# A change to a kernel

A Trainium2 kernel in raw Bass. Each change is traced through the code before it is run; then its result is given, and at the end why.

## The reference

~~~python
import numpy as np
import jax
import jax.numpy as jnp
def _softmax(x, axis=-1):
    return jax.nn.softmax(x, axis=axis)
def _gelu(x):
    return jax.nn.gelu(x, approximate=True)
def _silu(x):
    return jax.nn.silu(x)
def _sigmoid(x):
    return jax.nn.sigmoid(x)
def _layernorm(x, axis=-1, eps=1e-05):
    m = jnp.mean(x, axis=axis, keepdims=True)
    v = jnp.var(x, axis=axis, keepdims=True)
    return (x - m) / jnp.sqrt(v + eps)
def _scatter_add(tgt, idx, src, axis=0):
    return tgt.at[idx].add(src)
def _segment_sum(src, seg, n):
    return jax.ops.segment_sum(src, seg, n)
kernel_name = 'mk_decoder_postln_d1_seqx_r4_70ca60'
def setup_inputs(seed: int=0):
    np.random.seed(seed)
    _w = jnp.asarray
    def _rec_inputs():
        import jax
        import jax.numpy as jnp
        _rk = jax.random.key(seed)
        x = 7.22e-05 + 1 * jax.random.normal(jax.random.fold_in(_rk, 1), (64, 256, 256), jnp.float32)
        _lenS = 256 - jax.random.randint(jax.random.fold_in(_rk, 7), (64,), 0, max(1, 256 // 4) + 1, jnp.int32)
        _lenS2 = 77 - jax.random.randint(jax.random.fold_in(_rk, 8), (64,), 0, max(1, 77 // 4) + 1, jnp.int32)
        _ctx_1024P = jax.random.normal(jax.random.fold_in(_rk, 11), (64, 16, 256), jnp.float32)
        _ctx_1024c = jax.random.dirichlet(jax.random.fold_in(_rk, 511), 0.3 * jnp.ones((16,), jnp.float32), (64, 77))
        _ctx_1024t = jnp.einsum('bsk,bkd->bsd', _ctx_1024c, _ctx_1024P)
        _ctx_1024t = _ctx_1024t * jax.lax.rsqrt(jnp.mean(jnp.square(_ctx_1024t)) + 1e-12) * 0.953939
        ctx_1024 = 4.13588e-05 + 0.999923 * (_ctx_1024t + 0.3 * jax.random.normal(jax.random.fold_in(_rk, 611), (64, 77, 256), jnp.float32))
        return (x, ctx_1024)
    x, ctx_1024 = _rec_inputs()
    def _L0_attn_setup():
        import jax, jax.numpy as jnp
        import numpy as np
        N_HEAD = 16
        key = jax.random.key(seed)
        ks = jax.random.split(key, 9)
        B, S, E = (2, 512, 256)
        sd = 1.0 / np.sqrt(E)
        inp = {'x': jax.random.normal(ks[0], (B, S, E), dtype=jnp.float32), 'Wq': jax.random.normal(ks[1], (E, E), dtype=jnp.float32) * sd, 'bq': jnp.zeros((E,), dtype=jnp.float32), 'Wk': jax.random.normal(ks[2], (E, E), dtype=jnp.float32) * sd, 'bk': jnp.zeros((E,), dtype=jnp.float32), 'Wv': jax.random.normal(ks[3], (E, E), dtype=jnp.float32) * sd, 'bv': jnp.zeros((E,), dtype=jnp.float32), 'Wp': jax.random.normal(ks[4], (E, E), dtype=jnp.float32) * sd, 'bp': jnp.zeros((E,), dtype=jnp.float32)}
        return inp
    _L0_attn_all = _L0_attn_setup()
    _L0_attn_in = {k: v for k, v in _L0_attn_all.items() if k in ('Wq', 'bq', 'Wk', 'bk', 'Wv', 'bv', 'Wp', 'bp')}
    del _L0_attn_all
    def _L0_xattn_setup():
        import jax, jax.numpy as jnp
        import numpy as np
        NEG_INF = 1000000000.0
        key = jax.random.key(seed)
        kq, kv = jax.random.split(key)
        B, T, D = (4, 512, 256)
        query = jax.random.normal(kq, (B, T, D), dtype=jnp.float32)
        value = jax.random.normal(kv, (B, T, D), dtype=jnp.float32)
        return {'query': query, 'value': value}
    _L0_xattn_all = _L0_xattn_setup()
    _L0_xattn_in = {k: v for k, v in _L0_xattn_all.items() if k in ()}
    del _L0_xattn_all
    def _L0_ffn_setup():
        import jax, jax.numpy as jnp
        import numpy as np
        EPS = 1e-05
        @jax.custom_vjp
        def ste_quantize(w):
            scale = jnp.maximum(jnp.mean(jnp.abs(w)), EPS)
            return jnp.clip(jnp.round(w / scale), -1.0, 1.0)
        def _ste_fwd(w):
            return (ste_quantize(w), None)
        def _ste_bwd(_, g):
            return (g,)
        ste_quantize.defvjp(_ste_fwd, _ste_bwd)
        key = jax.random.key(seed)
        k1, k2 = jax.random.split(key)
        x = jax.random.normal(k1, (8, 2048, 256), dtype=jnp.float32)
        weight = jax.random.normal(k2, (256, 256), dtype=jnp.float32) * 0.02
        return {'x': x, 'weight': weight}
    _L0_ffn_all = _L0_ffn_setup()
    _L0_ffn_in = {k: v for k, v in _L0_ffn_all.items() if k in ('weight',)}
    del _L0_ffn_all
    return {'x': x, 'ctx_1024': ctx_1024, 'L0_attn_Wq': _L0_attn_in['Wq'], 'L0_attn_bq': _L0_attn_in['bq'], 'L0_attn_Wk': _L0_attn_in['Wk'], 'L0_attn_bk': _L0_attn_in['bk'], 'L0_attn_Wv': _L0_attn_in['Wv'], 'L0_attn_bv': _L0_attn_in['bv'], 'L0_attn_Wp': _L0_attn_in['Wp'], 'L0_attn_bp': _L0_attn_in['bp'], 'L0_ffn_weight': _L0_ffn_in['weight']}
def reference(x, ctx_1024, L0_attn_Wq, L0_attn_bq, L0_attn_Wk, L0_attn_bk, L0_attn_Wv, L0_attn_bv, L0_attn_Wp, L0_attn_bp, L0_ffn_weight):
    import jax
    import jax.numpy as jnp
    def _L0_attn_ref(x, Wq, bq, Wk, bk, Wv, bv, Wp, bp):
        import jax, jax.numpy as jnp
        import numpy as np
        N_HEAD = 16
        B, S, E = x.shape
        H = N_HEAD
        D = E // H
        def split(h):
            return h.reshape(B, S, H, D).transpose(0, 2, 1, 3)
        q = split(x @ Wq.T + bq)
        k = split(x @ Wk.T + bk)
        v = split(x @ Wv.T + bv)
        scale = 1.0 / jnp.sqrt(jnp.asarray(D, dtype=x.dtype))
        attn = jnp.einsum('bhsd,bhtd->bhst', q, k) * scale
        causal = jnp.tril(jnp.ones((S, S), dtype=bool))
        attn = jnp.where(causal[None, None], attn, jnp.asarray(-jnp.inf, dtype=attn.dtype))
        attn = jax.nn.softmax(attn, axis=-1)
        y = jnp.einsum('bhst,bhtd->bhsd', attn, v)
        y = y.transpose(0, 2, 1, 3).reshape(B, S, E)
        return y @ Wp.T + bp
    def _L0_xattn_ref(query, value):
        import jax, jax.numpy as jnp
        import numpy as np
        NEG_INF = 1000000000.0
        k = value
        scores = jnp.einsum('bqd,bkd->bqk', query, k)
        Tq, Tv = (scores.shape[-2], scores.shape[-1])
        causal_mask = jnp.tril(jnp.ones((Tq, Tv), dtype=bool))
        scores = scores - NEG_INF * (~causal_mask).astype(scores.dtype)
        weights = jax.nn.softmax(scores, axis=-1)
        result = jnp.einsum('bqv,bvd->bqd', weights, value)
        return result
    def _L0_ffn_ref(x, weight):
        import jax, jax.numpy as jnp
        import numpy as np
        EPS = 1e-05
        @jax.custom_vjp
        def ste_quantize(w):
            scale = jnp.maximum(jnp.mean(jnp.abs(w)), EPS)
            return jnp.clip(jnp.round(w / scale), -1.0, 1.0)
        def _ste_fwd(w):
            return (ste_quantize(w), None)
        def _ste_bwd(_, g):
            return (g,)
        ste_quantize.defvjp(_ste_fwd, _ste_bwd)
        w_ternary = ste_quantize(weight)
        scale = jnp.maximum(jnp.mean(jnp.abs(weight)), EPS)
        return jnp.einsum('bsi,oi->bso', x, w_ternary * scale)
    x = _layernorm(x + _L0_attn_ref(x, L0_attn_Wq, L0_attn_bq, L0_attn_Wk, L0_attn_bk, L0_attn_Wv, L0_attn_bv, L0_attn_Wp, L0_attn_bp), axis=-1)
    x = _layernorm(x + _L0_xattn_ref(x, ctx_1024), axis=-1)
    x = _layernorm(x + _L0_ffn_ref(x, L0_ffn_weight), axis=-1)
    return x
_drawn_inputs = setup_inputs
def setup_inputs(seed=0):
    import zlib
    import numpy as np
    out = dict(_drawn_inputs(seed))
    spreads = {'L0_attn_bq': (0.0, 0.1),
     'L0_attn_bk': (0.0, 0.1),
     'L0_attn_bv': (0.0, 0.1),
     'L0_attn_bp': (0.0, 0.1)}
    factors = {}
    for name, (base, spread) in spreads.items():
        noise = np.random.default_rng([zlib.crc32(name.encode()), seed]).standard_normal(out[name].shape)
        drawn = base * np.exp(spread * noise) if base else spread * noise
        out[name] = jnp.asarray(drawn.astype(out[name].dtype))
    for name, factor in factors.items():
        out[name] = (out[name] * factor).astype(out[name].dtype)
    return out
~~~

## The kernel

This version passes the check below. Parts that the changes do not touch are left out, as marked.

~~~python
from contextlib import ExitStack
import concourse.bass as bass
from concourse import mybir
F32 = mybir.dt.float32
F32R = mybir.dt.float32r
BF16 = mybir.dt.bfloat16
ALU = mybir.AluOpType
ACT = mybir.ActivationFunctionType
AX = mybir.AxisListType
P = 128
HEADS = 16
DH = 16
QUADS = 4
PB = 2
SLOTS = 24
HW = 32
NPARTS = 6
KROWS = NPARTS * DH
LEAD = 10
NEG = -1.0e30
EPS = 1e-5
def decoder_layer(nc, x, ctx_in, wq, bq, wk, bk, wv, bv, wp, bp, wf, out):
    B, S, E = x.shape
    C = ctx_in.shape[1]
    NP = B // PB
    T = S // P
    KT = PB * T
    EC = E // P
    TOK = PB * S
    CP = 80
    SCALE = float(DH) ** -0.5
# ... lines 32 to 35 left out
    with ExitStack() as ctx:
        def sb(name, shape, dt=F32):
            return ctx.enter_context(nc.sbuf_tensor(name, shape, dt))
        def bank(name):
            return ctx.enter_context(nc.psum_tensor(name, [P, 512], F32))
        class Signal:
            def __init__(self, name, per, step=1):
                self.sem = ctx.enter_context(nc.semaphore(name))
                self.per, self.step = per, step
            def value(self, pair, k):
                return pair * (self.per * self.step) + k * self.step
        def need(eng, signal, pair, k):
            v = signal.value(pair, k)
            if isinstance(v, int) and v <= 0:
                return
            eng.wait_ge(signal.sem, v)
        def need_apart(eng, signal, pair, k):
            v = signal.value(pair, k)
            if isinstance(v, int):
                return need(eng, signal, pair, k)
            v = eng.to_reg(v)
            eng.wait_ge(cst, CONSTANTS)
            eng.wait_ge(signal.sem, v)
        ps_av, ps_head = bank("ps_av"), bank("ps_head")
        ps_tail, ps_max, ps_st = ([bank(f"{n}{i}") for i in range(2)] for n in ("ps_tail", "ps_max", "ps_st"))
        ident = sb("ident", [P, P])
        ident_b = sb("ident_b", [P, P], BF16)
        causal_b = sb("causal_b", [P, 4, P], BF16)
        xmask = sb("xmask", [P, KT, C])
        neg_half = sb("neg_half", [P, KT])
        ones = sb("ones", [P, P])
        zeros = sb("zeros", [P, PB * T * 4])
        w_raw = sb("w_raw", [P, 5, EC, E])
        wT_hi = [sb(f"wT_hi{i}", [P, EC, E], F32R) for i in range(4)]
# ... lines 70 to 83 left out
        rest = sb("rest", [P, 2, TOK])
        stack = [sb(f"stack{i}", [P, HEADS, TOK], BF16) for i in range(2)]
        v_ext = sb("v_ext", [P, KT, HEADS, HW])
        rowmax = sb("rowmax", [P, 2, PB, T, 4])
        rowmax2 = sb("rowmax2", [P, 2, PB, 4])
        negmax = sb("negmax", [P, PB, T, 2, 4], BF16)
        negmax_t = sb("negmax_t", [8, TOK], BF16)
        probs = sb("probs", [P, 2, 6, 512])
        xres = sb("xres", [P, KT, E])
        ctx_sb = sb("ctx_sb", [C, PB, E])
        ctxT = sb("ctxT", [P, PB * EC, CP])
        y_sb = sb("y_sb", [P, QUADS, PB, S])
        rden = sb("rden", [P, KT, HEADS])
# ... lines 97 to 119 left out
        W_IN = 16 * 9
        w_in = Signal("w_in", 1, W_IN)
        x_in = Signal("x_in", 1, 16)
        xres_in = Signal("xres_in", 1, 16)
        ctx_landed = Signal("ctx_landed", 1, 16)
        stack_in = [[Signal(f"{n}_stack_in{q}", 4, 16) for n in "qk"] for q in range(QUADS)]
        mrow_in = [Signal(f"mrow_in{q}", 1, 16) for q in range(QUADS)]
        out_done = [Signal(f"out_done{b}", 1, 16) for b in range(PB)]
        mm_xT, mm_qk, mm_v = Signal("mm_xT", 2), Signal("mm_qk", 4), Signal("mm_v", 2)
        mm_mT, mm_ctxT = Signal("mm_mT", 4), Signal("mm_ctxT", 1)
        mm_max, mm_st, mm_av = Signal("mm_max", SLOTS), Signal("mm_st", SLOTS), Signal("mm_av", 8)
        mm_y, mm_ynT, mm_proj = Signal("mm_y", 4), Signal("mm_ynT", 2), Signal("mm_proj", 2)
        mm_h1T, mm_sc, mm_pT = Signal("mm_h1T", 2), Signal("mm_sc", 1), Signal("mm_pT", 1)
        mm_xav, mm_h2T, mm_ffn = Signal("mm_xav", 2), Signal("mm_h2T", 2), Signal("mm_ffn", 2)
        xT_hi_ok, qk_hi_ok, v_ok = Signal("xT_hi_ok", 2), Signal("qk_hi_ok", 4), Signal("v_ok", 2)
# ... lines 135 to 145 left out
        neghi_ok, negmax_ok = Signal("neghi_ok", 4), Signal("negmax_ok", 4)
        sel_ok, low_ok, xres_ok = Signal("sel_ok", SLOTS), Signal("low_ok", 4), Signal("xres_ok", 1)
        rstd_ok, shift_ok = Signal("rstd_ok", 3), Signal("shift_ok", 3)
        cst = ctx.enter_context(nc.semaphore("cst"))
        CONSTANTS = 10 + KT
        vcst = ctx.enter_context(nc.semaphore("vcst"))
        prep_mm = ctx.enter_context(nc.semaphore("prep_mm"))
        prep_hi = ctx.enter_context(nc.semaphore("prep_hi"))
        prep_lo = ctx.enter_context(nc.semaphore("prep_lo"))
        block = ctx.enter_context(nc.Block())
        def run(eng, iteration):
            iteration(-1, load=True, head=True)
            iteration(0, load=True, head=True, main=True)
            iteration(1, load=True, head=True, main=True, tail=True)
            iteration(2, load=True, head=True, main=True, tail=True, late=True)
            with eng.Fori(3, NP - 2) as p:
                iteration(p, load=True, head=True, main=True, tail=True, late=True)
            iteration(NP - 2, head=True, main=True, tail=True, late=True)
            iteration(NP - 1, main=True, tail=True, late=True)
            iteration(NP, tail=True, late=True)
            iteration(NP + 1, late=True)
        def max_unit(p, s, main, head):
            if s + LEAD < SLOTS:
                return (p, s + LEAD) if main else None
            return (p + 1, s + LEAD - SLOTS) if head else None
        MT_SLOT = {21: 0, 3: 1, 9: 2, 15: 3}
        STACK_SLOT = {0: ((3, 1),), 3: ((3, 0),), 9: ((0, 0),), 11: ((0, 1),),
                      14: ((1, 0),), 16: ((1, 1),), 19: ((2, 0),), 21: ((2, 1),)}
        X_SLOT, RES_SLOT, BIAS_SLOT = 4, 2, 3
        XT_SLOT, XT_HI_SLOT, XT_LO_SLOT = {3: 0, 4: 1}, {3.5: 0, 4: 1}, {3.5: 0, 4: 1}
        QK_SLOT = {5: (0, 0), 7.5: (0, 1), 14.5: (1, 0), 16: (1, 1)}
        QK_HI_SLOT = {5: (0, 0), 7.5: (0, 1), 14.5: (1, 0), 16: (1, 1)}
        QK_REST_SLOT = {5.5: (0, 0), 8: (0, 1), 14.5: (1, 0), 16.5: (1, 1)}
        QK_MID_SLOT = {6.5: (0, 0), 8.5: (0, 1), 16: (1, 0), 18.5: (1, 1)}
        QK_LOW_SLOT = {7: (0, 0), 10: (0, 1), 17: (1, 0), 20: (1, 1)}
        V_SLOT, V_READ_SLOT = {0: 0, 1.5: 1}, {0: 0, 2.5: 1}
        HEADS_SLOT, DIVIDE_SLOT = {6: (0, 1), 8: (2, 3)}, {6.5: (0, 1), 8.5: (2, 3)}
        YNT_SLOT, YNT_HI_SLOT, YNT_LO_SLOT = 10.5, 10.5, 10.5
        PROJ_SLOT, PROJ_READ_SLOT = {12: 0, 13: 1}, {12: 0, 13: 1}
        CTXT_SLOT, CTXT_READ_SLOT = 13, 13.5
        STATS_SLOT, POW_SLOT = {13.5: 0, 22: 1, 28.5: 2}, {14: 0, 24: 1, 29: 2}
        NORM_SLOT = {14: (0, 0), 15: (0, 1), 24.5: (1, 0), 25: (1, 1), 30.5: (2, 0), 36.5: (2, 1)}
        H1T_SLOT, H1T_READ_SLOT = 16.5, 16.5
        SCORE_SLOT, SCORE_MAX_SLOT, SOFTMAX_SLOT = 18, 18, 19.5
        PT_SLOT, PT_READ_SLOT, RSUM_SLOT = 20, 20.5, 21
        XAV_SLOT, XAV_READ_SLOT = 22, {22: (0, 1)}
        H2T_SLOT, H2T_HI_SLOT, H2T_LO_SLOT = 26.5, 26.5, 26.5
        FFN_SLOT, FFN_READ_SLOT = {28: 0, 28.5: 1}, {28: 0, 28.5: 1}
        STORE_SLOT = 39
        def stages(p, s, tail, late):
            return [(p - 2, s + SLOTS)] * late + [(p - 1, s)] * tail
        HI, HI_COPIES = (0, 2), (slice(1, 3), slice(3, 5))
        MID, MIDS, LOW = (3, 0), (slice(3, 6, 2), slice(0, 6, 5)), (4, 1)
        @block.sync
        def _(sp):
            sp.dma_start(xt[:, :, :], x_tiles[:, 0:KT, :]).then_inc(x_in.sem, 16)
            for i, w in enumerate((wq, wk, wv, wp, wf)):
                sp.dma_start(w_raw[:, i], w.rearrange("(c p) e -> p c e", p=P)).then_inc(w_in.sem, 16)
            with nc.allow_non_contiguous_dma(reason="biases by partition"):
                for i, b in enumerate((bq, bk)):
                    sp.dma_start(bqk[:, i, :], b.rearrange("(c p) -> p c", p=P)).then_inc(w_in.sem, 16)
                sp.dma_start(bv_col[:, :], bv.rearrange("(c p) -> p c", p=P)).then_inc(w_in.sem, 16)
            sp.dma_start(bp_row[:, :], bp.rearrange("(a e) -> a e", a=1)).then_inc(w_in.sem, 16)
            def copy_stack(q, i, pair):
                c = q // 2
                need_apart(sp, copies_ok, pair, 2 * c + i + 1)
                need_apart(sp, low_ok, pair, 2 * c + i + 1)
                need_apart(sp, mm_st, pair - 1, 6 * q + 6)
                for j in range(4):
                    h = 4 * q + j
                    r = h % 8
                    sp.dma_start(stack[i][0:KROWS, h, :], parts[i][DH * r:DH * r + DH, c, :, :])\
                        .then_inc(stack_in[q][i].sem, 16)
            def iteration(p, load=False, head=False, main=False, tail=False, late=False):
                for s in range(SLOTS):
                    if s == X_SLOT and load:
                        need_apart(sp, mm_xT, p + 1, 2)
                        sp.dma_start(xt[:, :, :], x_tiles[:, bass.ds((p + 2) * KT, KT), :])\
                            .then_inc(x_in.sem, 16)
                    if s == RES_SLOT and tail:
                        need_apart(sp, z_ok, p - 2, 2)
                        sp.dma_start(xres[:, :, :], x_tiles[:, bass.ds((p - 1) * KT, KT), :])\
                            .then_inc(xres_in.sem, 16)
                        need_apart(sp, mm_xav, p - 2, 2)
                        sp.dma_start(ctx_sb[:, :, :], ctx_rows[:, bass.ds((p - 1) * PB, PB), :])\
                            .then_inc(ctx_landed.sem, 16)
                    if s in MT_SLOT and (main if MT_SLOT[s] else head):
                        q, pair = MT_SLOT[s], p + (MT_SLOT[s] == 0)
                        need_apart(sp, mT_ok, pair, q + 1)
                        sp.dma_start(stack[0][KROWS:KROWS + 2, 4 * q:4 * q + 4, :], negmax_t[:, :])\
                            .then_inc(mrow_in[q].sem, 16)
                    for q, i in STACK_SLOT.get(s, ()):
                        if q == 3 and main:
                            copy_stack(q, i, p)
                        if q < 3 and head:
                            copy_stack(q, i, p + 1)
                    for pair, a in stages(p, s, tail, late):
                        if a == STORE_SLOT:
                            for b in range(PB):
                                need_apart(sp, norm_ok, pair, 5 + b)
                                sp.dma_start(out_tiles[:, bass.ds(pair * KT + T * b, T), :],
                                             o_sb[:, T * b:T * b + T, :]).then_inc(out_done[b].sem, 16)
            run(sp, iteration)
            for b in range(PB):
                sp.wait_ge(out_done[b].sem, 16 * NP)
        @block.gpsimd
        def _(pool):
            pool.memset(ident[:, :], 0.0).then_inc(cst, 1)
            pool.memset(ident_b[:, :], 0.0).then_inc(cst, 1)
            pool.memset(causal_b[:, :, :], 0.0).then_inc(cst, 1)
            pool.memset(xmask[:, :, :], 0.0).then_inc(cst, 1)
            pool.memset(neg_half[:, :], -0.5).then_inc(cst, 1)
            pool.memset(ones[:, :], 1.0).then_inc(cst, 1)
            pool.memset(zeros[:, :], 0.0).then_inc(cst, 1)
            pool.wait_ge(cst, 7)
            for m in (ident, ident_b):
                pool.affine_select(out=m[:, :], in_=m[:, :], compare_op=ALU.not_equal, fill=1.0, base=0,
                                   pattern=[[-1, P]], channel_multiplier=1).then_inc(cst, 1)
            pool.affine_select(out=causal_b[:, :, :], in_=causal_b[:, :, :], compare_op=ALU.is_ge, fill=NEG,
                               base=0, pattern=[[0, 4], [-1, P]], channel_multiplier=1).then_inc(cst, 1)
            for b in range(PB):
                for t in range(T):
                    k = T * b + t
                    pool.affine_select(out=xmask[:, k, :], in_=xmask[:, k, :], compare_op=ALU.is_ge,
                                       fill=-1.0e9, base=P * t, pattern=[[-1, C]],
                                       channel_multiplier=1).then_inc(cst, 1)
            def iteration(p, load=False, head=False, main=False, tail=False, late=False):
                for s in range(SLOTS):
                    if main:
# ... lines 275 to 279 left out
                        pool.affine_select(out=part, in_=part, compare_op=ALU.is_ge, fill=0.0, base=0,
                                           pattern=[[0, n], [1, P]], channel_multiplier=-1)\
                            .then_inc(sel_ok.sem, 1)
                    unit = max_unit(p, s, main, head)
                    if unit and unit[1] % 6 == 5:
                        pair, n = unit
                        q = n // 6
                        m = rowmax[:, q % 2]
                        need(pool, max2_ok, pair, q + 1)
                        need(pool, mm_mT, pair, q)
                        mx = m.rearrange("p b t j -> p (b t) j")
                        hi, lo = (negmax[:, :, :, i, :].rearrange("p b t j -> p (b t) j") for i in range(2))
                        pool.tensor_tensor(out=hi, in0=mx, in1=zeros[:, :].rearrange("p (k j) -> p k j", j=4),
                                           op=ALU.add).then_inc(neghi_ok.sem, 1)
                        need(pool, neghi_ok, pair, q + 1)
                        pool.tensor_tensor(out=lo, in0=mx, in1=hi, op=ALU.subtract).then_inc(negmax_ok.sem, 1)
                    if s == BIAS_SLOT and tail:
                        need(pool, xres_in, p - 1, 1)
                        if isinstance(p, int) and p == 1:
                            pool.wait_ge(prep_lo, 5)
                        pool.tensor_tensor(out=xres[:, :, :], in0=xres[:, :, :],
                                           in1=bias_bc[:, :].unsqueeze(1).to_broadcast([P, KT, E]),
# ... lines 302 to 320 left out
        def _(act):
            for i in range(5):
                act.wait_ge(prep_mm, i + 2)
                dst = wfT if i == 4 else wT_hi[i]
                act.activation(dst[:, :, :].rearrange("p c e -> p (c e)"), ps_tail[0][:, :] if i % 2 else ps_head[:, :],
                               ACT.Copy).then_inc(prep_hi, 1)
            def normalize(pair, ln, b, dst):
                need(act, shift_ok, pair, ln + 1)
                for k in (T * b, T * b + 1):
                    last = act.activation(dst[:, k, :], zs[ln % 2][:, k, :], ACT.Identity, bias=shift[:, k:k + 1],
                                          scale=rstd[:, k:k + 1])
                last.then_inc(norm_ok.sem, 1)
            def after_attention(pair, a):
                if a in NORM_SLOT:
                    ln, b = NORM_SLOT[a]
                    if ln == 2:
                        need(act, out_done[b], pair - 1, 1)
                    normalize(pair, ln, b, (h1, h2, o_sb)[ln])
                if a == YNT_HI_SLOT:
                    for c in range(EC):
                        need(act, mm_ynT, pair, c + 1)
                        act.activation(ynT_hi[:, c, :], ps_tail[c][:, :], ACT.Copy).then_inc(ynT_hi_ok.sem, 1)
                if a == CTXT_READ_SLOT:
                    need(act, mm_ctxT, pair, 1)
                    act.activation(ctxT[:, :, 0:C],
                                   ps_tail[0][:, 0:PB * EC * CP].rearrange("p (n c) -> p n c", c=CP)[:, :, 0:C],
                                   ACT.Copy).then_inc(ctxT_ok.sem, 1)
                if a == H1T_READ_SLOT:
                    for c in range(EC):
                        need(act, mm_h1T, pair, c + 1)
                        act.activation(h1T[:, c, :], ps_tail[c][:, :], ACT.Copy).then_inc(h1T_ok.sem, 1)
                if a == SOFTMAX_SLOT:
                    need(act, nmx_ok, pair, 1)
                    need(act, rsum_ok, pair - 1, 1)
                    for k in range(KT):
                        last = act.activation(p2[:, k, :], sc[:, k, :], ACT.Exp, bias=nmx[:, k:k + 1],
                                              accum_out=ssum[:, k:k + 1])
                    last.then_inc(p2_ok.sem, 1)
                if a == PT_READ_SLOT:
                    need(act, mm_pT, pair, 1)
                    act.activation(p2T[:, :], ps_tail[1][0:C, :], ACT.Copy).then_inc(p2T_ok.sem, 1)
                if a == H2T_HI_SLOT:
                    for c in range(EC):
                        need(act, mm_h2T, pair, c + 1)
                        act.activation(h2T_hi[:, c, :], ps_tail[c][:, :], ACT.Copy).then_inc(h2T_hi_ok.sem, 1)
            def iteration(p, load=False, head=False, main=False, tail=False, late=False):
                for s in range(SLOTS):
# ... lines 368 to 374 left out
                    if yq is not None and (tail if yq == 3 else main):
# ... lines 376 to 378 left out
                        act.activation(y_sb[:, yq, :, :].rearrange("p b s -> p (b s)"), ps_av[:, :],
                                       ACT.Copy).then_inc(y_ok.sem, 1)
                    if s in MT_SLOT and (main if MT_SLOT[s] else head):
                        q, pair = MT_SLOT[s], p + (MT_SLOT[s] == 0)
                        need(act, mm_mT, pair, q + 1)
                        need(act, mrow_in[(q - 1) % 4], pair - (q == 0), 1)
                        act.activation(negmax_t[:, :], ps_av[:, :].bitcast(BF16)[0:8, 0:TOK], ACT.Copy)\
                            .then_inc(mT_ok.sem, 1)
                    for t in (s, s + 0.5):
                        if t in QK_MID_SLOT and head:
# ... lines 389 to 391 left out
                            act.activation(parts[i][:, c, MIDS[i], :], rest[:, i:i + 1, :].to_broadcast([P, 2, TOK]),
                                           ACT.Copy).then_inc(mid_ok.sem, 1)
                        for pair, a in stages(p, t, tail, late):
                            after_attention(pair, a)
                        if t in XT_HI_SLOT and head:
                            c = XT_HI_SLOT[t]
                            need(act, mm_xT, p + 1, c + 1)
                            act.activation(xT_hi[:, c, :], ps_head[:, :], ACT.Copy).then_inc(xT_hi_ok.sem, 1)
                        if t in QK_HI_SLOT and head:
                            c, i = QK_HI_SLOT[t]
                            n = 2 * c + i + 1
                            need(act, mm_qk, p + 1, n)
                            for q in (2 * c, 2 * c + 1):
                                need(act, stack_in[q][i], p, 4)
                            act.activation(parts[i][:, c, HI[i], :], ps_head[:, :], ACT.Identity,
                                           bias=bqk[:, i, c:c + 1]).then_inc(qk_hi_ok.sem, 1)
                        if t in V_READ_SLOT and main:
# ... lines 409 to 411 left out
                            act.activation(v_ext[:, T * b:T * b + T, :, 0:DH].rearrange("p t h d -> p (t h) d"),
                                           ps_head[:, :].rearrange("p (n d) -> p n d", d=DH),
                                           ACT.Copy).then_inc(v_ok.sem, 1)
            run(act, iteration)
        @block.vector
        def _(dve):
            steps = [0]
            def step(ins):
                steps[0] += 1
                ins.then_inc(vcst, 1)
                dve.wait_ge(vcst, steps[0])
            dve.memset(v_ext[:, :, :, :], 0.0).then_inc(vcst, 1)
            dve.memset(stack[1][KROWS:KROWS + 2, :, :], 1.0).then_inc(vcst, 1)
            steps[0] = 2
            dve.wait_ge(vcst, 2)
            step(dve.memset(v_ext[:, :, :, DH:DH + 1], 1.0))
            dve.wait_ge(w_in.sem, W_IN)
            step(dve.tensor_reduce(wf_abs[:, :], w_raw[:, 4], axis=AX.XY, op=ALU.add,
# ... lines 430 to 445 left out
            dve.wait_ge(prep_mm, 7)
            dve.tensor_copy(bias_bc[:, :], ps_av[:, 0:E]).then_inc(prep_lo, 1)
            def statistics(pair, ln):
                for b in range(PB):
# ... lines 450 to 460 left out
            def after_attention(pair, a):
# ... lines 462 to 521 left out
                if a in STATS_SLOT:
                    statistics(pair, STATS_SLOT[a])
            def iteration(p, load=False, head=False, main=False, tail=False, late=False):
                for s in range(SLOTS):
                    unit = max_unit(p, s, main, head)
                    if unit:
# ... lines 528 to 532 left out
                        dve.tensor_reduce(rowmax2[:, q % 2, b, :] if u == 2 else rowmax[:, q % 2, b, u, :],
                                          ps_max[n % 2][:, :].rearrange("p (j c) -> p j c", c=P),
                                          axis=AX.X, op=ALU.max, negate=True).then_inc(max_ok.sem, 1)
                        if n % 6 == 5:
                            need(dve, max_ok, pair, n + 1)
# ... lines 538 to 562 left out
        def _(pe):
            def three_passes(dst, st_hi, st_lo, mv_hi, mv_lo, chunks):
                n = 0
                for c in range(chunks):
                    for a, m in ((st_hi, mv_hi), (st_hi, mv_lo), (st_lo, mv_hi)):
                        last = pe.matmul(dst, a(c), m(c), start=(n == 0), stop=(n == 3 * chunks - 1))
                        n += 1
                return last
            pe.wait_ge(cst, 9)
            pe.wait_ge(vcst, 4)
            pe.matmul(ps_av[:, 0:1], ones[:, :], wf_abs[:, :], start=True, stop=True).then_inc(prep_mm, 1)
            pe.wait_ge(w_in.sem, W_IN)
            def transpose_weights(i, src):
                dst = ps_tail[0] if i % 2 else ps_head
                for ci in range(EC):
                    for co in range(EC):
                        last = pe.transpose(dst[:, ci * E + co * P:ci * E + co * P + P],
                                            src[:, co, ci * P:(ci + 1) * P], ident[:, :])
                last.then_inc(prep_mm, 1)
            for i in range(4):
                if i >= 2:
                    pe.wait_ge(prep_lo, i - 1)
                transpose_weights(i, w_raw[:, i])
            pe.wait_ge(vcst, 12)
            pe.wait_ge(prep_lo, 4)
            transpose_weights(4, wf_q)
            n = 0
            for c in range(EC):
                for part in (wT_hi[3], wT_lo[3]):
                    pe.matmul(ps_av[:, 0:E], bv_bc[:, c, :], part[:, c, :].bitcast(F32), start=(n == 0), stop=False)
                    n += 1
            pe.matmul(ps_av[:, 0:E], ones[0:1, :], bp_row[:, :], start=False, stop=True).then_inc(prep_mm, 1)
            pe.wait_ge(prep_hi, 5)
            pe.wait_ge(prep_lo, 5)
            def after_attention(pair, a):
                if a in FFN_SLOT:
                    b = FFN_SLOT[a]
                    need(pe, h2T_lo_ok, pair, 2)
# ... lines 601 to 682 left out
            def iteration(p, load=False, head=False, main=False, tail=False, late=False):
                for s in range(SLOTS):
                    if main:
# ... lines 686 to 690 left out
                        for j in (range(4) if u == 2 else range(2 * u, 2 * u + 2)):
# ... lines 692 to 696 left out
                            last = pe.matmul(ps_st[s % 2][:, at:at + queries.stop - queries.start],
                                             stack[1][0:KROWS + 2, h, keys], stack[0][0:KROWS + 2, h, queries],
                                             start=True, stop=True)
                        last.then_inc(mm_st.sem, 1)
                    unit = max_unit(p, s, main, head)
                    if unit:
                        pair, n = unit
                        q, b, u = n // 6, n // 3 % 2, n % 3
                        if n % 6 == 0:
                            for i in range(2):
                                need(pe, stack_in[q][i], pair, 4)
                        need(pe, max_ok, pair, n - 1)
                        t0 = b * S
                        queries = slice(t0, t0 + P) if u == 0 else slice(t0 + P, t0 + S)
                        keys = slice(t0 + P, t0 + S) if u == 2 else slice(t0, t0 + P)
                        if u != 1:
                            pe.matmul(ps_max[n % 2][:, :], ident_b[:, :],
                                      causal_b[:, :, :].rearrange("p j c -> p (j c)"), start=True, stop=False)
                        for j in range(4):
                            h = 4 * q + j
                            last = pe.matmul(ps_max[n % 2][:, P * j:P * j + P], stack[0][0:KROWS, h, queries],
                                             stack[1][0:KROWS, h, keys], start=(u == 1), stop=(u == 1 or j == 3))
                        last.then_inc(mm_max.sem, 1)
                    av = {5: (0, 0), 8: (0, 1), 11: (1, 0), 14: (1, 1), 17: (2, 0), 20: (2, 1), 23: (3, 0),
                          2: (3, 1)}.get(s)
                    if av and (tail if s == 2 else main):
                        q, b = av
                        pair = p - (s == 2)
                        need(pe, sel_ok, pair, 6 * q + 3 * b + 3)
                        if q == 0:
                            need(pe, v_ok, pair, b + 1)
                        if b == 0:
                            need(pe, y_ok, pair, q)
                            if q < 3 or head:
                                need(pe, mT_ok, pair, q + 2)
                        for kb in range(T):
                            for j in range(4):
                                if kb == 0:
                                    pr = probs[:, q % 2, 3 * b + j // 2, S * (j % 2):S * (j % 2) + S]
                                else:
                                    pr = probs[:, q % 2, 3 * b + 2, P * j:P * j + P]
                                last = pe.matmul(ps_av[HW * j:HW * j + HW, b * S + kb * P:b * S + S],
                                                 v_ext[:, T * b + kb, 4 * q + j, :], pr,
                                                 start=(kb == 0), stop=(kb == 1), skip_group_check=True,
                                                 tile_position=(0, HW * j))
                        last.then_inc(mm_av.sem, 1)
                    if s in MT_SLOT and (main if MT_SLOT[s] else head):
                        q, pair = MT_SLOT[s], p + (MT_SLOT[s] == 0)
                        need(pe, negmax_ok, pair, q + 1)
                        need(pe, y_ok, pair, q - 1)
                        for b in range(PB):
                            for t in range(T):
                                at = (T * b + t) * P
                                last = pe.transpose(ps_av[:, :].bitcast(BF16)[0:8, at:at + P],
                                                    negmax[:, b, t, :, :].rearrange("p i j -> p (i j)"), ident_b[:, :])
                        last.then_inc(mm_mT.sem, 1)
                    for t in (s, s + 0.5):
                        for pair, a in stages(p, t, tail, late):
# ... lines 755 to 791 left out
_INS = ["x", "ctx_1024", "L0_attn_Wq", "L0_attn_bq", "L0_attn_Wk", "L0_attn_bk", "L0_attn_Wv", "L0_attn_bv",
        "L0_attn_Wp", "L0_attn_bp", "L0_ffn_weight"]
def kernel(**inputs):
# ... lines 795 to 800 left out
    for name in _INS:
        a = _np.ascontiguousarray(inputs[name])
        arrays[f"in_{name}"] = a
        args.append(nc.dram_tensor(f"in_{name}", a.shape, _mybir.dt.from_np(a.dtype), kind="ExternalInput").ap())
    shape = inputs["x"].shape
    args.append(nc.dram_tensor("out_0", shape, _mybir.dt.float32, kind="ExternalOutput").ap())
# ... lines 807 to 810 left out
~~~

## The check

Each version is built for the chip and then run in the instruction-level simulator with its race detector on. The run must end, and the outputs must be finite and agree with the reference within bounds. A version can fail by a data race, a semaphore race, a deadlock, NaN or inf, wrong values, a read of memory that it has not written, or a refusal by the build. The simulator fills memory that was never written with NaN and refuses most reads of bytes that still belong to an earlier tile. The race detector takes semaphore waits and drains, with what follows from them, as order. Queue order serves between TensorE's matmuls and transposes, except in the row-tile case below; on another engine it does not order a compute instruction's write after an earlier compute instruction's read, whatever the distance. It also counts as data races, when nothing orders them, two engines on one PSUM bank and 32-partition quadrant, reads included; two matmuls from different row tiles of one tiling mode into one bank and quadrant; and two Pool instructions in which different Q7 cores both read or both write the same 16 partitions, the cores being counted from each operand's start partition. A wait on an engine's compute instruction covers its earlier compute instructions. Most reads of SBUF or PSUM bytes last written under another tensor's name are refused, padding included.

## Change 1, to the kernel above

~~~diff
--- before.py
+++ after.py
@@ -17,8 +17,11 @@
 NPARTS = 6
 KROWS = NPARTS * DH
 LEAD = 10
-NEG = -1.0e30
 EPS = 1e-5
+LEVELS = 5
+MASK_LOW, MASK_HIGH = 1, 26
+KEY_EXP = [i * (MASK_HIGH - MASK_LOW) - 50 for i in range(LEVELS)]
+QUERY_EXP = [MASK_HIGH - KEY_EXP[0]] + [MASK_LOW - e for e in KEY_EXP[:-1]]
 def decoder_layer(nc, x, ctx_in, wq, bq, wk, bk, wv, bv, wp, bp, wf, out):
     B, S, E = x.shape
     C = ctx_in.shape[1]
@@ -60,7 +63,8 @@
         ps_tail, ps_max, ps_st = ([bank(f"{n}{i}") for i in range(2)] for n in ("ps_tail", "ps_max", "ps_st"))
         ident = sb("ident", [P, P])
         ident_b = sb("ident_b", [P, P], BF16)
-        causal_b = sb("causal_b", [P, 4, P], BF16)
+        mask_rows = [sb(f"mask_rows{i}", [P, P], BF16) for i in range(2)]
+        zero_rows = sb("zero_rows", [2 * 4, TOK], BF16)
         xmask = sb("xmask", [P, KT, C])
         neg_half = sb("neg_half", [P, KT])
         ones = sb("ones", [P, P])
@@ -86,8 +90,8 @@
         v_ext = sb("v_ext", [P, KT, HEADS, HW])
         rowmax = sb("rowmax", [P, 2, PB, T, 4])
         rowmax2 = sb("rowmax2", [P, 2, PB, 4])
-        negmax = sb("negmax", [P, PB, T, 2, 4], BF16)
-        negmax_t = sb("negmax_t", [8, TOK], BF16)
+        negmax = sb("negmax", [P, P], BF16)
+        negmax_t = sb("negmax_t", [2 * 4 * KT, P], BF16)
         probs = sb("probs", [P, 2, 6, 512])
         xres = sb("xres", [P, KT, E])
         ctx_sb = sb("ctx_sb", [C, PB, E])
@@ -122,7 +126,7 @@
         x_in = Signal("x_in", 1, 16)
         xres_in = Signal("xres_in", 1, 16)
         ctx_landed = Signal("ctx_landed", 1, 16)
-        stack_in = [[Signal(f"{n}_stack_in{q}", 4, 16) for n in "qk"] for q in range(QUADS)]
+        stack_in = [[Signal(f"{n}_stack_in{q}", 4 + (n == "q"), 16) for n in "qk"] for q in range(QUADS)]
         mrow_in = [Signal(f"mrow_in{q}", 1, 16) for q in range(QUADS)]
         out_done = [Signal(f"out_done{b}", 1, 16) for b in range(PB)]
         mm_xT, mm_qk, mm_v = Signal("mm_xT", 2), Signal("mm_qk", 4), Signal("mm_v", 2)
@@ -147,7 +151,8 @@
         sel_ok, low_ok, xres_ok = Signal("sel_ok", SLOTS), Signal("low_ok", 4), Signal("xres_ok", 1)
         rstd_ok, shift_ok = Signal("rstd_ok", 3), Signal("shift_ok", 3)
         cst = ctx.enter_context(nc.semaphore("cst"))
-        CONSTANTS = 10 + KT
+        CONSTANTS = 12 + 2 * LEVELS + KT
+        mask_in = ctx.enter_context(nc.semaphore("mask_in"))
         vcst = ctx.enter_context(nc.semaphore("vcst"))
         prep_mm = ctx.enter_context(nc.semaphore("prep_mm"))
         prep_hi = ctx.enter_context(nc.semaphore("prep_hi"))
@@ -169,7 +174,7 @@
                 return (p, s + LEAD) if main else None
             return (p + 1, s + LEAD - SLOTS) if head else None
         MT_SLOT = {21: 0, 3: 1, 9: 2, 15: 3}
-        STACK_SLOT = {0: ((3, 1),), 3: ((3, 0),), 9: ((0, 0),), 11: ((0, 1),),
+        STACK_SLOT = {0: ((3, 1),), 3: ((3, 0),), 8: ((0, 0),), 9: ((0, 1),),
                       14: ((1, 0),), 16: ((1, 1),), 19: ((2, 0),), 21: ((2, 1),)}
         X_SLOT, RES_SLOT, BIAS_SLOT = 4, 2, 3
         XT_SLOT, XT_HI_SLOT, XT_LO_SLOT = {3: 0, 4: 1}, {3.5: 0, 4: 1}, {3.5: 0, 4: 1}
@@ -177,7 +182,7 @@
         QK_HI_SLOT = {5: (0, 0), 7.5: (0, 1), 14.5: (1, 0), 16: (1, 1)}
         QK_REST_SLOT = {5.5: (0, 0), 8: (0, 1), 14.5: (1, 0), 16.5: (1, 1)}
         QK_MID_SLOT = {6.5: (0, 0), 8.5: (0, 1), 16: (1, 0), 18.5: (1, 1)}
-        QK_LOW_SLOT = {7: (0, 0), 10: (0, 1), 17: (1, 0), 20: (1, 1)}
+        QK_LOW_SLOT = {7: (0, 0), 9: (0, 1), 17: (1, 0), 20: (1, 1)}
         V_SLOT, V_READ_SLOT = {0: 0, 1.5: 1}, {0: 0, 2.5: 1}
         HEADS_SLOT, DIVIDE_SLOT = {6: (0, 1), 8: (2, 3)}, {6.5: (0, 1), 8.5: (2, 3)}
         YNT_SLOT, YNT_HI_SLOT, YNT_LO_SLOT = 10.5, 10.5, 10.5
@@ -206,11 +211,19 @@
                     sp.dma_start(bqk[:, i, :], b.rearrange("(c p) -> p c", p=P)).then_inc(w_in.sem, 16)
                 sp.dma_start(bv_col[:, :], bv.rearrange("(c p) -> p c", p=P)).then_inc(w_in.sem, 16)
             sp.dma_start(bp_row[:, :], bp.rearrange("(a e) -> a e", a=1)).then_inc(w_in.sem, 16)
+            sp.wait_ge(cst, CONSTANTS)
+            for i, first in enumerate((KROWS + 2, KROWS)):
+                sp.dma_start(stack[i][first:P, :, :].rearrange("p h (t c) -> p (h t) c", c=P),
+                             mask_rows[i][first:P, :].unsqueeze(1).to_broadcast([P - first, HEADS * KT, P]))\
+                    .then_inc(mask_in, 16)
             def copy_stack(q, i, pair):
                 c = q // 2
+                need_apart(sp, mm_st, pair - 1, 6 * q + 6)
+                if i == 0:
+                    sp.dma_start(stack[0][KROWS:KROWS + 2, 4 * q:4 * q + 4, :], zero_rows[:, :])\
+                        .then_inc(stack_in[q][0].sem, 16)
                 need_apart(sp, copies_ok, pair, 2 * c + i + 1)
                 need_apart(sp, low_ok, pair, 2 * c + i + 1)
-                need_apart(sp, mm_st, pair - 1, 6 * q + 6)
                 for j in range(4):
                     h = 4 * q + j
                     r = h % 8
@@ -252,17 +265,29 @@
         def _(pool):
             pool.memset(ident[:, :], 0.0).then_inc(cst, 1)
             pool.memset(ident_b[:, :], 0.0).then_inc(cst, 1)
-            pool.memset(causal_b[:, :, :], 0.0).then_inc(cst, 1)
             pool.memset(xmask[:, :, :], 0.0).then_inc(cst, 1)
             pool.memset(neg_half[:, :], -0.5).then_inc(cst, 1)
             pool.memset(ones[:, :], 1.0).then_inc(cst, 1)
             pool.memset(zeros[:, :], 0.0).then_inc(cst, 1)
-            pool.wait_ge(cst, 7)
+            pool.memset(zero_rows[:, :], 0.0).then_inc(cst, 1)
+            pool.memset(mask_rows[0][:, :], 0.0).then_inc(cst, 1)
+            pool.memset(mask_rows[1][:, :], 0.0).then_inc(cst, 1)
+            pool.wait_ge(cst, 9)
             for m in (ident, ident_b):
                 pool.affine_select(out=m[:, :], in_=m[:, :], compare_op=ALU.not_equal, fill=1.0, base=0,
                                    pattern=[[-1, P]], channel_multiplier=1).then_inc(cst, 1)
-            pool.affine_select(out=causal_b[:, :, :], in_=causal_b[:, :, :], compare_op=ALU.is_ge, fill=NEG,
-                               base=0, pattern=[[0, 4], [-1, P]], channel_multiplier=1).then_inc(cst, 1)
+            mq, mk = (m[KROWS:P, :] for m in mask_rows)
+            for i in range(LEVELS):
+                pool.wait_ge(cst, 11 + 2 * i)
+                pool.affine_select(out=mq, in_=mq, compare_op=ALU.is_ge, fill=-(2.0 ** QUERY_EXP[LEVELS - 1 - i]),
+                                   base=2 * LEVELS - (LEVELS - 1 - i), pattern=[[1, P]],
+                                   channel_multiplier=-LEVELS).then_inc(cst, 1)
+                pool.affine_select(out=mk, in_=mk, compare_op=ALU.not_equal, fill=2.0 ** KEY_EXP[i],
+                                   base=2 * LEVELS - i, pattern=[[1, P]],
+                                   channel_multiplier=-LEVELS).then_inc(cst, 1)
+            pool.wait_ge(cst, 11 + 2 * LEVELS)
+            pool.memset(mask_rows[1][KROWS:KROWS + 2, :], 1.0).then_inc(cst, 1)
+            pool.wait_ge(cst, 12 + 2 * LEVELS)
             for b in range(PB):
                 for t in range(T):
                     k = T * b + t
@@ -288,7 +313,8 @@
                         need(pool, max2_ok, pair, q + 1)
                         need(pool, mm_mT, pair, q)
                         mx = m.rearrange("p b t j -> p (b t) j")
-                        hi, lo = (negmax[:, :, :, i, :].rearrange("p b t j -> p (b t) j") for i in range(2))
+                        hi, lo = (negmax[:, 4 * KT * i:4 * KT * i + 4 * KT].rearrange("p (j k) -> p k j", k=KT)
+                                  for i in range(2))
                         pool.tensor_tensor(out=hi, in0=mx, in1=zeros[:, :].rearrange("p (k j) -> p k j", j=4),
                                            op=ALU.add).then_inc(neghi_ok.sem, 1)
                         need(pool, neghi_ok, pair, q + 1)
@@ -382,7 +408,7 @@
                         q, pair = MT_SLOT[s], p + (MT_SLOT[s] == 0)
                         need(act, mm_mT, pair, q + 1)
                         need(act, mrow_in[(q - 1) % 4], pair - (q == 0), 1)
-                        act.activation(negmax_t[:, :], ps_av[:, :].bitcast(BF16)[0:8, 0:TOK], ACT.Copy)\
+                        act.activation(negmax_t[:, :], ps_av[:, :].bitcast(BF16)[0:2 * 4 * KT, 0:P], ACT.Copy)\
                             .then_inc(mT_ok.sem, 1)
                     for t in (s, s + 0.5):
                         if t in QK_MID_SLOT and head:
@@ -402,7 +428,7 @@
                             n = 2 * c + i + 1
                             need(act, mm_qk, p + 1, n)
                             for q in (2 * c, 2 * c + 1):
-                                need(act, stack_in[q][i], p, 4)
+                                need(act, stack_in[q][i], p, stack_in[q][i].per)
                             act.activation(parts[i][:, c, HI[i], :], ps_head[:, :], ACT.Identity,
                                            bias=bqk[:, i, c:c + 1]).then_inc(qk_hi_ok.sem, 1)
                         if t in V_READ_SLOT and main:
@@ -421,7 +447,7 @@
                 ins.then_inc(vcst, 1)
                 dve.wait_ge(vcst, steps[0])
             dve.memset(v_ext[:, :, :, :], 0.0).then_inc(vcst, 1)
-            dve.memset(stack[1][KROWS:KROWS + 2, :, :], 1.0).then_inc(vcst, 1)
+            dve.memset(negmax[:, :], 0.0).then_inc(vcst, 1)
             steps[0] = 2
             dve.wait_ge(vcst, 2)
             step(dve.memset(v_ext[:, :, :, DH:DH + 1], 1.0))
@@ -568,7 +594,7 @@
                         last = pe.matmul(dst, a(c), m(c), start=(n == 0), stop=(n == 3 * chunks - 1))
                         n += 1
                 return last
-            pe.wait_ge(cst, 9)
+            pe.wait_ge(cst, 11)
             pe.wait_ge(vcst, 4)
             pe.matmul(ps_av[:, 0:1], ones[:, :], wf_abs[:, :], start=True, stop=True).then_inc(prep_mm, 1)
             pe.wait_ge(w_in.sem, W_IN)
@@ -594,6 +620,7 @@
             pe.matmul(ps_av[:, 0:E], ones[0:1, :], bp_row[:, :], start=False, stop=True).then_inc(prep_mm, 1)
             pe.wait_ge(prep_hi, 5)
             pe.wait_ge(prep_lo, 5)
+            pe.wait_ge(mask_in, 32)
             def after_attention(pair, a):
                 if a in FFN_SLOT:
                     b = FFN_SLOT[a]
@@ -704,51 +731,45 @@
                         q, b, u = n // 6, n // 3 % 2, n % 3
                         if n % 6 == 0:
                             for i in range(2):
-                                need(pe, stack_in[q][i], pair, 4)
+                                need(pe, stack_in[q][i], pair, stack_in[q][i].per)
                         need(pe, max_ok, pair, n - 1)
                         t0 = b * S
                         queries = slice(t0, t0 + P) if u == 0 else slice(t0 + P, t0 + S)
                         keys = slice(t0 + P, t0 + S) if u == 2 else slice(t0, t0 + P)
-                        if u != 1:
-                            pe.matmul(ps_max[n % 2][:, :], ident_b[:, :],
-                                      causal_b[:, :, :].rearrange("p j c -> p (j c)"), start=True, stop=False)
+                        depth = KROWS if u == 1 else P
                         for j in range(4):
                             h = 4 * q + j
-                            last = pe.matmul(ps_max[n % 2][:, P * j:P * j + P], stack[0][0:KROWS, h, queries],
-                                             stack[1][0:KROWS, h, keys], start=(u == 1), stop=(u == 1 or j == 3))
+                            last = pe.matmul(ps_max[n % 2][:, P * j:P * j + P], stack[0][0:depth, h, queries],
+                                             stack[1][0:depth, h, keys], start=True, stop=True)
                         last.then_inc(mm_max.sem, 1)
-                    av = {5: (0, 0), 8: (0, 1), 11: (1, 0), 14: (1, 1), 17: (2, 0), 20: (2, 1), 23: (3, 0),
-                          2: (3, 1)}.get(s)
+                    av = {8: (0, (0, 1)), 14: (1, (0, 1)), 20: (2, (0, 1)), 23: (3, (0,)), 2: (3, (1,))}.get(s)
                     if av and (tail if s == 2 else main):
-                        q, b = av
+                        q, batches = av
                         pair = p - (s == 2)
-                        need(pe, sel_ok, pair, 6 * q + 3 * b + 3)
+                        need(pe, sel_ok, pair, 6 * q + 3 * batches[-1] + 3)
                         if q == 0:
-                            need(pe, v_ok, pair, b + 1)
-                        if b == 0:
+                            need(pe, v_ok, pair, 2)
+                        if batches[0] == 0:
                             need(pe, y_ok, pair, q)
                             if q < 3 or head:
                                 need(pe, mT_ok, pair, q + 2)
-                        for kb in range(T):
-                            for j in range(4):
-                                if kb == 0:
-                                    pr = probs[:, q % 2, 3 * b + j // 2, S * (j % 2):S * (j % 2) + S]
-                                else:
-                                    pr = probs[:, q % 2, 3 * b + 2, P * j:P * j + P]
-                                last = pe.matmul(ps_av[HW * j:HW * j + HW, b * S + kb * P:b * S + S],
-                                                 v_ext[:, T * b + kb, 4 * q + j, :], pr,
-                                                 start=(kb == 0), stop=(kb == 1), skip_group_check=True,
-                                                 tile_position=(0, HW * j))
-                        last.then_inc(mm_av.sem, 1)
+                        for b in batches:
+                            for kb in range(T):
+                                for j in range(4):
+                                    if kb == 0:
+                                        pr = probs[:, q % 2, 3 * b + j // 2, S * (j % 2):S * (j % 2) + S]
+                                    else:
+                                        pr = probs[:, q % 2, 3 * b + 2, P * j:P * j + P]
+                                    last = pe.matmul(ps_av[HW * j:HW * j + HW, b * S + kb * P:b * S + S],
+                                                     v_ext[:, T * b + kb, 4 * q + j, :], pr,
+                                                     start=(kb == 0), stop=(kb == 1), skip_group_check=True,
+                                                     tile_position=(0, HW * j))
+                            last.then_inc(mm_av.sem, 1)
                     if s in MT_SLOT and (main if MT_SLOT[s] else head):
                         q, pair = MT_SLOT[s], p + (MT_SLOT[s] == 0)
                         need(pe, negmax_ok, pair, q + 1)
                         need(pe, y_ok, pair, q - 1)
-                        for b in range(PB):
-                            for t in range(T):
-                                at = (T * b + t) * P
-                                last = pe.transpose(ps_av[:, :].bitcast(BF16)[0:8, at:at + P],
-                                                    negmax[:, b, t, :, :].rearrange("p i j -> p (i j)"), ident_b[:, :])
+                        last = pe.transpose(ps_av[:, :].bitcast(BF16)[:, 0:P], negmax[:, :], ident_b[:, :])
                         last.then_inc(mm_mT.sem, 1)
                     for t in (s, s + 0.5):
                         for pair, a in stages(p, t, tail, late):
~~~

### Trace

1. Hunks in order.
- Constants: `NEG` goes; `LEVELS`=5, `KEY_EXP`, `QUERY_EXP` arrive.
- Buffers: `causal_b` becomes `mask_rows[2]` [128,128] bf16 and `zero_rows` [8,512]. `negmax` becomes [128,128], `negmax_t` [32,128].
- Semaphores: the q side of `stack_in` has 5 DMAs per pair; `CONSTANTS`=26; `mask_in` is new.
- Slots: copy (0,0) moves 9→8, copy (0,1) 11→9, low part (0,1) 10→9.
- Sync: two mask DMAs; a zero DMA in `copy_stack`; its `mm_st` wait comes first.
- Pool: mask construction and new `hi`/`lo` columns. Scalar: `negmax_t` read of 32 rows, `.per` in a wait. Vector: memset of `negmax` in place of `stack[1]` rows 96:98.
- Tensor: waits cst 11 and mask_in 32; maxima at depth 128 without the `ident_b` matmul; AV batches merged; one transpose per quad.

2. Mask values. `KEY_EXP` = [-50,-25,0,25,50]; `QUERY_EXP` = [76,51,26,1,-24]. In the slice from partition 96, let x be the row and m = 5(x-2). `mk` puts 2^KEY_EXP[i] where c = m+i. `mq` runs l = 4..0 and fills where c < m+l, so the smallest such l wins: c<m has l=0, c=m has l=1, c=m+3 has l=4, c=m+4 stays 0.
Query before the block: exponents 26..126, all masked. Query m+l-1 against key m+i: exponent 1+25(i-l+1). A future key gives at least 26, the diagonal 1, a past key at most -24. Each key sits in one row only, x=2..27, which covers 0..127. Rows 28..31 have zero keys. The largest magnitude, 2^126, is finite in fp32, and powers of two are exact in bf16.

3. Does the -2 on the diagonal spoil values? It enters only `ps_max`. The row maximum is at most 2 too low, and softmax does not depend on the shift when the same shift serves numerator and sum. `mm_st` reads `0:KROWS + 2`, so no mask row enters the scores. For query m+4 the diagonal gets 0 and later keys in other rows get 2^76·2^KEY_EXP ≥ 2^26, still masked. The values hold, given that channels count from the slice's first partition, which the base of `2 * LEVELS` assumes; the Trainium skill does not say.

4. Pool counts and cores. Memsets: ident, ident_b, xmask, neg_half, ones, zeros, zero_rows and two masks = 9, matching the wait. Identities bring 11. The loop waits 11,13,...,19 before each pair of selects; after it, 21, then the memset of ones gives 22, then four xmask selects give 26. Cores count from the operand's start: a slice at 96 is served by cores 0 and 1, a full operand by 6 and 7 there. The changes of start are fenced by the waits on 11 and on 22, and within the loop both selects start at 96. In-place rewrites are separated by the loop wait. Tensor's cst 11 covers ident, ident_b and ones.

5. Who writes stack rows 96..127? `stack[0][98:128]` and `stack[1][96:128]` come from the mask DMAs after cst 26. The view `p (h t) c` has steps 512 and 128 with four t, so it merges; 64 blocks match the broadcast source. Both increment mask_in and the only wait is the full 32. `stack[0][96:98]` gets zeros by DMA, counted in `stack_in[q][0]`; Tensor waits the full five, 80 per pair, before unit 0. No unwritten row is read at depth 128.

6. Can the zero DMA collide with the max rows there? For pair p+1 it follows `mm_st` of pair p, count 6q+6, the last score reader. The max-row DMA waits `mT_ok`, hence `mm_mT`, `negmax_ok`, `max2_ok`, the six maxima, and so the landed zeros. That chain closes both directions.

7. Semaphore question: scalar waits `stack_in[q][0]` of pair p at slot 5 for 80(p+1). The next pair's zero DMA for q=0 now needs only `mm_st` count 6, not `copies_ok`, so it may increment before that wait executes. But those score matmuls follow Tensor's wait on all five DMAs of pair p. The semaphore therefore already stands at 80(p+1) when the new DMA is issued; its increments cannot stand in for missing ones. At p=-1 the value is -80+80=0, skipped. The threshold has one set of producers. Detector strictness on this overlap is the residual doubt. Other waits on `stack_in`, if any, are in left-out lines.

8. `negmax`: hi occupies columns 0:16 as j*4+k, lo 16:32. Vector zeroes all 128 columns and waits vcst 2 before it can raise `max2_ok`, which Pool waits for. The transpose puts row i*16+j*4+k; the flattened DMA to [2,4,512] is i, j, k*128+c, which agrees. 32·128 = 2·4·512; the old [8,512] source also differed in rank from its destination. Pool's overwrite waits `mm_mT`.

9. The transpose now touches all four quadrants of `ps_av`. Slot 21 (next q=0) waits y_ok 4p+3, quad 2 evacuated; slot 3 waits the previous pair's four; slot 9 waits quad 0; slot 15 quad 1. AV of those quads was issued at 20, at 23 and 2, at 8 and at 14. So no live AV data lies in the bank. The next AV, at 8 (q=0), waits mT_ok 2; at 23 it waits mT_ok 5. Bank conflicts with scalar are closed by `need(pe, mT_ok, pair, q + 2)`. Output and input are both bf16, 128 by 128, even and aligned.

10. AV batches: slot 8 waits sel 6 and v_ok 2, raised from slots 5 and 2.5. `mm_av` still gets one increment per batch, eight per pair. Slot 23 waits sel 21; slot 2 has batches (1,) and waits sel 24. The start of b=1 clears bits after b=0 has finished both kb passes, so sums stand. Probability buffers are reused from slot 12 for quad 2, after 8. The later b=0 increment reaches no visible consumer before slot 8.

11. Maxima: four single matmuls with start=True on disjoint 128-column spans; clearing bits leaves data, as the Trainium skill's PSUM page says, and nothing accumulates. Depth 128 replaces the former identity matmul of the same depth.

12. Deadlock: copy (0,0) at 8 needs mid 6.5, low 7 and scores of slot 5. Copy (0,1) at 9 needs mid 8.5 and low 9. Sync's slot 9 transfer for q=2 needs maxima up to unit 17 at slot 7 and Tensor's transpose at 9. Tensor first needs q0 of the next pair at slot 14. Copy (3,1) at slot 0 needs slot 23 of the pair before. All point backwards; the bodies of the low part are left out.

13. SBUF per partition: -1024 +512 +1024 +192 -768 bytes, a slight decrease.

14. Forecast: no certain fault. The riskiest new access is the depth-128 read of `stack[0]` rows 96:98, closed by `need(pe, stack_in[q][i], pair, stack_in[q][i].per)`. The remaining doubt is the early zero DMA's increments of step 7. A pass is expected.

Verdict before the run: it passes the check (chance of passing: 80 in 100).

### Result

The version passed the check. It also gave the right result on a Trainium2 chip.

## Why change 1 passed

A near version produced NaN or inf:

~~~text
NonfiniteError: ps_max0 has 18800 nonfinite elements, 28.6865234375%
~~~

From that version to this one:

~~~diff
--- before.py
+++ after.py
@@ -20,7 +20,7 @@
 EPS = 1e-5
 LEVELS = 5
-MASK_LOW, MASK_HIGH = -16, 38
-KEY_EXP = [MASK_HIGH - 127 + i * (MASK_HIGH - MASK_LOW) for i in range(LEVELS)]
-QUERY_EXP = [127] + [MASK_LOW - e for e in KEY_EXP[:-1]]
+MASK_LOW, MASK_HIGH = 1, 26
+KEY_EXP = [i * (MASK_HIGH - MASK_LOW) - 50 for i in range(LEVELS)]
+QUERY_EXP = [MASK_HIGH - KEY_EXP[0]] + [MASK_LOW - e for e in KEY_EXP[:-1]]
 def decoder_layer(nc, x, ctx_in, wq, bq, wk, bk, wv, bv, wp, bp, wf, out):
     B, S, E = x.shape
~~~

The easiest place to break was the size of the mask products. Each masked entry is one `QUERY_EXP` power times one `KEY_EXP` power, summed in fp32 by the depth-128 matmul into `ps_max`. `QUERY_EXP = [MASK_HIGH - KEY_EXP[0]] + ...` with `MASK_LOW, MASK_HIGH = 1, 26` gives query exponents 76, 51, 26, 1, -24 against keys -50 to 50, so the largest product is 2^126, which is finite.

The near version had queries 127, 73, 19, -35, -89 and keys -89, -35, 19, 73, 127. Each factor is legal alone, but products reach 2^254. The overflowing ones are 127 with 19, 73 or 127; 73 with 73 or 127; and 19 with 127.

In one 128-column span the earlier queries give 15·(0+1+...+24) = 4500, plus 125 from the last, three-key block. The own-block queries give 25·3 = 75. That is 4700, and four heads give 18800, exactly the message's count of 65536 elements in `ps_max0`.

The rule is the message's: nonfinite values in `ps_max0` fail. The fp32 sum comes from the skill's TensorE page, and the exponents from the code.

The trace in hindsight. Step 2 decided it: "The largest magnitude, 2^126, is finite in fp32" is right, 76+50, and the near run shows that this margin was the live risk. The trace's last step named the rows 96:98 read as riskiest, and step 5 had already closed that. The run settles the doubt of step 7 about the early zero DMA's increments on `stack_in`, and the assumption in step 3 that the channel count of `affine_select` starts at the slice's first partition: the exact 4700 per span agrees with that layout. Step 12 rested partly on left-out lines for the low parts.

To carry over. When a mask moves from an added constant into powers of two multiplied inside a matmul, add the exponents for every query and key pairing, earlier blocks included, and check that the largest product is finite in fp32 and that the unmasked ones stay small.
